# Cross-attention phase: software pipeline deepened from two to three trips, with the context load and transposes split from the layer-norm path, across all engines

A Trainium2 kernel in raw Bass, reviewed for correctness before it was run.

## The reference

~~~python
import numpy as np
import jax
import jax.numpy as jnp
def _softmax(x, axis=-1):
    return jax.nn.softmax(x, axis=axis)
def _gelu(x):
    return jax.nn.gelu(x, approximate=True)
def _silu(x):
    return jax.nn.silu(x)
def _sigmoid(x):
    return jax.nn.sigmoid(x)
def _layernorm(x, axis=-1, eps=1e-05):
    m = jnp.mean(x, axis=axis, keepdims=True)
    v = jnp.var(x, axis=axis, keepdims=True)
    return (x - m) / jnp.sqrt(v + eps)
def _scatter_add(tgt, idx, src, axis=0):
    return tgt.at[idx].add(src)
def _segment_sum(src, seg, n):
    return jax.ops.segment_sum(src, seg, n)
kernel_name = 'mk_decoder_preln_d1_seqx_r4_562931'
def setup_inputs(seed: int=0):
    np.random.seed(seed)
    _w = jnp.asarray
    def _rec_inputs():
        import jax
        import jax.numpy as jnp
        _rk = jax.random.key(seed)
        x = -0.0003929 + 0.9999 * jax.random.normal(jax.random.fold_in(_rk, 1), (16, 256, 256), jnp.float32)
        _lenS = 256 - jax.random.randint(jax.random.fold_in(_rk, 7), (16,), 0, max(1, 256 // 4) + 1, jnp.int32)
        _lenS2 = 256 - jax.random.randint(jax.random.fold_in(_rk, 8), (16,), 0, max(1, 256 // 4) + 1, jnp.int32)
        _ctx_512P = jax.random.normal(jax.random.fold_in(_rk, 11), (16, 16, 128), jnp.float32)
        _ctx_512c = jax.random.dirichlet(jax.random.fold_in(_rk, 511), 0.3 * jnp.ones((16,), jnp.float32), (16, 256))
        _ctx_512t = jnp.einsum('bsk,bkd->bsd', _ctx_512c, _ctx_512P)
        _ctx_512t = _ctx_512t * jax.lax.rsqrt(jnp.mean(jnp.square(_ctx_512t)) + 1e-12) * 0.953939
        ctx_512 = 4.13588e-05 + 0.999923 * (_ctx_512t + 0.3 * jax.random.normal(jax.random.fold_in(_rk, 611), (16, 256, 128), jnp.float32))
        return (x, ctx_512)
    x, ctx_512 = _rec_inputs()
    def _L0_attn_setup():
        import jax, jax.numpy as jnp
        import numpy as np
        EPS = float(np.finfo(np.float32).eps)
        B, S, F_, E, H = (8, 1024, 256, 256, 16)
        HD = E // H
        LAYER = 1
        LAMBDA_INIT = 0.8 - 0.6 * float(np.exp(-0.3 * (LAYER - 1)))
        SCALE = 1.0 / float(np.sqrt(E // 2))
        def _rms(x, g):
            return x * jax.lax.rsqrt(jnp.mean(x * x, axis=-1, keepdims=True) + EPS) * g
        key = jax.random.key(seed)
        ks = jax.random.split(key, 7)
        x = jax.random.normal(ks[0], (B, S, F_), jnp.float32)
        s = 0.02
        Wq = jax.random.normal(ks[1], (E, F_), jnp.float32) * s
        Wk = jax.random.normal(ks[2], (E, F_), jnp.float32) * s
        Wv = jax.random.normal(ks[3], (E, F_), jnp.float32) * s
        W1 = jax.random.normal(ks[4], (E, E), jnp.float32) * s
        W2 = jax.random.normal(ks[5], (E, E), jnp.float32) * s
        lambda_params = jnp.full((4,), 0.8, jnp.float32)
        g1 = jnp.ones((F_,), jnp.float32)
        g2 = jnp.ones((HD,), jnp.float32)
        g3 = jnp.ones((E,), jnp.float32)
        return dict(x=x, Wq=Wq, Wk=Wk, Wv=Wv, lambda_params=lambda_params, g1=g1, g2=g2, g3=g3, W1=W1, W2=W2)
    _L0_attn_all = _L0_attn_setup()
    _L0_attn_in = {k: v for k, v in _L0_attn_all.items() if k in ('Wq', 'Wk', 'Wv', 'lambda_params', 'g1', 'g2', 'g3', 'W1', 'W2')}
    del _L0_attn_all
    def _L0_xattn_setup():
        import jax, jax.numpy as jnp
        import numpy as np
        B, LQ, LK = (8, 512, 512)
        QD, KD, VD = (256, 128, 128)
        key = jax.random.key(seed)
        ks = jax.random.split(key, 9)
        s = 0.02
        return {'query': jax.random.normal(ks[0], (B, LQ, QD), jnp.float32), 'key': jax.random.normal(ks[1], (B, LK, KD), jnp.float32), 'value': jax.random.normal(ks[2], (B, LK, VD), jnp.float32), 'Wq': jax.random.normal(ks[3], (QD, QD), jnp.float32) * s, 'bq': jnp.zeros((QD,), jnp.float32), 'Wk': jax.random.normal(ks[4], (KD, QD), jnp.float32) * s, 'bk': jnp.zeros((QD,), jnp.float32), 'Wv': jax.random.normal(ks[5], (VD, QD), jnp.float32) * s, 'bv': jnp.zeros((QD,), jnp.float32)}
    _L0_xattn_all = _L0_xattn_setup()
    _L0_xattn_in = {k: v for k, v in _L0_xattn_all.items() if k in ('Wq', 'bq', 'Wk', 'bk', 'Wv', 'bv')}
    del _L0_xattn_all
    def _L0_ffn_setup():
        import jax, jax.numpy as jnp
        import numpy as np
        B, S, D_MODEL, D_FF, E, R, TOP_K = (4, 512, 256, 1024, 8, 16, 2)
        key = jax.random.key(seed)
        ks = jax.random.split(key, 9)
        sd = 1.0 / np.sqrt(D_MODEL)
        return {'hidden_states': jax.random.normal(ks[0], (B, S, D_MODEL), jnp.float32), 'wi': jax.random.normal(ks[1], (D_FF, D_MODEL), jnp.float32) * sd, 'bi': jax.random.normal(ks[2], (D_FF,), jnp.float32) * 0.01, 'wo': jax.random.normal(ks[3], (D_MODEL, D_FF), jnp.float32) * (1.0 / np.sqrt(D_FF)), 'bo': jax.random.normal(ks[4], (D_MODEL,), jnp.float32) * 0.01, 'lora_A': jax.random.normal(ks[5], (E, R, D_MODEL), jnp.float32) * sd, 'lora_B': jax.random.normal(ks[6], (E, D_FF, R), jnp.float32) * 0.02, 'gate_w': jax.random.normal(ks[7], (E, D_MODEL), jnp.float32) * sd, 'gate_b': jax.random.normal(ks[8], (E,), jnp.float32) * 0.01}
    _L0_ffn_all = _L0_ffn_setup()
    _L0_ffn_in = {k: v for k, v in _L0_ffn_all.items() if k in ('wi', 'bi', 'wo', 'bo', 'lora_A', 'lora_B', 'gate_w', 'gate_b')}
    del _L0_ffn_all
    return {'x': x, 'ctx_512': ctx_512, 'L0_attn_Wq': _L0_attn_in['Wq'], 'L0_attn_Wk': _L0_attn_in['Wk'], 'L0_attn_Wv': _L0_attn_in['Wv'], 'L0_attn_lambda_params': _L0_attn_in['lambda_params'], 'L0_attn_g1': _L0_attn_in['g1'], 'L0_attn_g2': _L0_attn_in['g2'], 'L0_attn_g3': _L0_attn_in['g3'], 'L0_attn_W1': _L0_attn_in['W1'], 'L0_attn_W2': _L0_attn_in['W2'], 'L0_xattn_Wq': _L0_xattn_in['Wq'], 'L0_xattn_bq': _L0_xattn_in['bq'], 'L0_xattn_Wk': _L0_xattn_in['Wk'], 'L0_xattn_bk': _L0_xattn_in['bk'], 'L0_xattn_Wv': _L0_xattn_in['Wv'], 'L0_xattn_bv': _L0_xattn_in['bv'], 'L0_ffn_wi': _L0_ffn_in['wi'], 'L0_ffn_bi': _L0_ffn_in['bi'], 'L0_ffn_wo': _L0_ffn_in['wo'], 'L0_ffn_bo': _L0_ffn_in['bo'], 'L0_ffn_lora_A': _L0_ffn_in['lora_A'], 'L0_ffn_lora_B': _L0_ffn_in['lora_B'], 'L0_ffn_gate_w': _L0_ffn_in['gate_w'], 'L0_ffn_gate_b': _L0_ffn_in['gate_b']}
def reference(x, ctx_512, L0_attn_Wq, L0_attn_Wk, L0_attn_Wv, L0_attn_lambda_params, L0_attn_g1, L0_attn_g2, L0_attn_g3, L0_attn_W1, L0_attn_W2, L0_xattn_Wq, L0_xattn_bq, L0_xattn_Wk, L0_xattn_bk, L0_xattn_Wv, L0_xattn_bv, L0_ffn_wi, L0_ffn_bi, L0_ffn_wo, L0_ffn_bo, L0_ffn_lora_A, L0_ffn_lora_B, L0_ffn_gate_w, L0_ffn_gate_b):
    import jax
    import jax.numpy as jnp
    def _L0_attn_ref(x, Wq, Wk, Wv, lambda_params, g1, g2, g3, W1, W2):
        import jax, jax.numpy as jnp
        import numpy as np
        EPS = float(np.finfo(np.float32).eps)
        B, S, F_, E, H = (8, 1024, 256, 256, 16)
        HD = E // H
        LAYER = 1
        LAMBDA_INIT = 0.8 - 0.6 * float(np.exp(-0.3 * (LAYER - 1)))
        SCALE = 1.0 / float(np.sqrt(E // 2))
        def _rms(x, g):
            return x * jax.lax.rsqrt(jnp.mean(x * x, axis=-1, keepdims=True) + EPS) * g
        b, s_len, _ = x.shape
        xn = _rms(x, g1)
        Q = jnp.einsum('bsf,ef->bse', xn, Wq).reshape(b, s_len, H, HD)
        K = jnp.einsum('bsf,ef->bse', xn, Wk).reshape(b, s_len, H, HD)
        V = jnp.einsum('bsf,ef->bse', xn, Wv).reshape(b, s_len, H, HD)
        pQ = jax.nn.elu(Q)
        pK = jax.nn.elu(K)
        Q1, Q2 = jnp.split(pQ, 2, axis=-1)
        K1, K2 = jnp.split(pK, 2, axis=-1)
        kv1 = jnp.einsum('bshe,bshd->bsed', K1, V) * SCALE
        kv2 = jnp.einsum('bshe,bshd->bsed', K2, V) * SCALE
        w1 = jnp.einsum('bshe,bsed->bshd', Q1, kv1)
        w2 = jnp.einsum('bshe,bsed->bshd', Q2, kv2)
        lmb = jnp.exp(lambda_params[0] * lambda_params[1]) - jnp.exp(lambda_params[2] * lambda_params[3]) + LAMBDA_INIT
        attn = w1 - lmb * w2
        attn = (1.0 - LAMBDA_INIT) * _rms(attn, g2)
        attn = attn.reshape(b, s_len, E)
        attn = _rms(attn, g3) + attn
        h = jax.nn.gelu(jnp.einsum('bse,fe->bsf', attn, W1), approximate=False)
        out = jnp.einsum('bsf,ef->bse', h, W2) + attn
        return out
    def _L0_xattn_ref(query, key, value, Wq, bq, Wk, bk, Wv, bv):
        import jax, jax.numpy as jnp
        import numpy as np
        B, LQ, LK = (8, 512, 512)
        QD, KD, VD = (256, 128, 128)
        q = jnp.einsum('bld,de->ble', query, Wq) + bq
        k = jnp.einsum('bld,de->ble', key, Wk) + bk
        v = jnp.einsum('bld,de->ble', value, Wv) + bv
        scores = jnp.einsum('bqe,bke->bqk', q, k)
        attn = jax.nn.softmax(scores, axis=-1)
        out = jnp.einsum('bqk,bke->bqe', attn, v)
        return out
    def _L0_ffn_ref(hidden_states, wi, bi, wo, bo, lora_A, lora_B, gate_w, gate_b):
        import jax, jax.numpy as jnp
        import numpy as np
        B, S, D_MODEL, D_FF, E, R, TOP_K = (4, 512, 256, 1024, 8, 16, 2)
        logits = jnp.einsum('bsd,ed->bse', hidden_states, gate_w) + gate_b
        scores = jax.nn.softmax(logits, axis=-1)
        top_v, top_i = jax.lax.top_k(scores, TOP_K)
        val_sum = top_v.sum(axis=-1)
        out = jnp.zeros_like(hidden_states)
        for e in range(E):
            count = (top_i == e).sum(axis=-1).astype(hidden_states.dtype)
            gate = count * val_sum
            inter = jnp.einsum('bsd,fd->bsf', hidden_states, wi) + bi + jnp.einsum('bsr,fr->bsf', jnp.einsum('bsd,rd->bsr', hidden_states, lora_A[e]), lora_B[e])
            h = jax.nn.relu(inter)
            expert_out = jnp.einsum('bsf,df->bsd', h, wo) + bo
            out = out + gate[..., None] * expert_out
        return out
    x = x + _L0_attn_ref(_layernorm(x, axis=-1), L0_attn_Wq, L0_attn_Wk, L0_attn_Wv, L0_attn_lambda_params, L0_attn_g1, L0_attn_g2, L0_attn_g3, L0_attn_W1, L0_attn_W2)
    x = x + _L0_xattn_ref(_layernorm(x, axis=-1), ctx_512, ctx_512, L0_xattn_Wq, L0_xattn_bq, L0_xattn_Wk, L0_xattn_bk, L0_xattn_Wv, L0_xattn_bv)
    x = x + _L0_ffn_ref(_layernorm(x, axis=-1), L0_ffn_wi, L0_ffn_bi, L0_ffn_wo, L0_ffn_bo, L0_ffn_lora_A, L0_ffn_lora_B, L0_ffn_gate_w, L0_ffn_gate_b)
    return x
_drawn_inputs = setup_inputs
def setup_inputs(seed=0):
    import zlib
    import numpy as np
    out = dict(_drawn_inputs(seed))
    spreads = {'L0_attn_lambda_params': (0.800000011920929, 0.2),
     'L0_attn_g1': (1.0, 0.2),
     'L0_attn_g2': (1.0, 0.2),
     'L0_attn_g3': (1.0, 0.2),
     'L0_xattn_bq': (0.0, 0.8),
     'L0_xattn_bk': (0.0, 0.8),
     'L0_xattn_bv': (0.0, 0.1)}
    factors = {'L0_ffn_bi': 8.0,
     'L0_ffn_bo': 8.0,
     'L0_ffn_lora_A': 2.816,
     'L0_ffn_lora_B': 2.797,
     'L0_ffn_gate_b': 8.0}
    for name, (base, spread) in spreads.items():
        noise = np.random.default_rng([zlib.crc32(name.encode()), seed]).standard_normal(out[name].shape)
        drawn = base * np.exp(spread * noise) if base else spread * noise
        out[name] = jnp.asarray(drawn.astype(out[name].dtype))
    for name, factor in factors.items():
        out[name] = (out[name] * factor).astype(out[name].dtype)
    return out
~~~

## The kernel before

This version passed the check below.

Parts that the change does not touch are left out, as marked.

~~~python
from contextlib import ExitStack
import numpy as np
import concourse.bass as bass
from concourse import mybir
F32 = mybir.dt.float32
F32R = mybir.dt.float32r
BF16 = mybir.dt.bfloat16
ALU = mybir.AluOpType
ACT = mybir.ActivationFunctionType
AX_X = mybir.AxisListType.X
P = 128
UNITS = 16
T = 256
TT = T // P
D = 256
KD = D // P
H, HD = 16, 16
GT = P // H
GROUPS = T // GT
C = 128
FF = 1024
FT = FF // P
EX, R = 8, 16
LN_EPS = 1e-5
RMS_EPS = float(np.finfo(np.float32).eps)
LAMBDA_INIT = 0.8 - 0.6 * float(np.exp(-0.3 * (1 - 1)))
HEAD_SCALE = 1.0 / float(np.sqrt(D // 2))
SLOT_FULL = 16 * (UNITS // 2)
class Unit:
    def __init__(self, pair, offset, least):
        self.pair, self.offset = pair, offset
        self.index = 2 * pair + offset
        self.slot = offset % 2
        self.turn = pair + offset // 2
# ... lines 35 to 39 left out
def nth(u, per_unit, k, loops=0):
    return u.index * per_unit + (k + loops * UNITS * per_unit)
def landed(u, dmas=1, loops=0):
    return u.turn * (16 * dmas) + 16 * dmas + loops * SLOT_FULL * dmas
def over_units(eng, units, stages):
    last = max(lag for lag, _ in stages)
    deepest = 4 if last <= 2 else 6
# ... lines 47 to 60 left out
def decoder(nc, x, ctx_512, Wq, Wk, Wv, lam, g1, g2, g3, W1, W2,
            xWq, xbq, xWk, xbk, xWv, xbv, wi, bi, wo, bo, lora_A, lora_B, gate_w, gate_b, out):
    assert x.shape == (UNITS, T, D)
    with ExitStack() as ctx:
        names = set()
        def sb(name, shape, dt=F32, where=ctx):
            return where.enter_context(nc.sbuf_tensor(name, shape, dt))
        def sem(name):
            assert name not in names
            names.add(name)
            return ctx.enter_context(nc.semaphore(name))
        bank = [ctx.enter_context(nc.psum_tensor(f"bank{i}", [P, 512], F32)) for i in range(8)]
# ... lines 73 to 99 left out
        qkv_d = nc.dram_tensor("qkv_scratch", (3, UNITS, T, D), F32).ap()
        w_d = nc.dram_tensor("attn_scratch", (UNITS, T, D), F32).ap()
        x1_d = nc.dram_tensor("x1_scratch", (UNITS, T, D), F32).ap()
        x2_d = nc.dram_tensor("x2_scratch", (UNITS, T, D), F32).ap()
        def tiles(dram):
            return dram.rearrange("u (i p) f -> u p i f", p=P)
        x_t, x1_t, x2_t, out_t, ctx_t = map(tiles, (x, x1_d, x2_d, out, ctx_512))
        with ExitStack() as a:
            n_in = sb("n_in", [P, 2, D], F32, a)
# ... lines 109 to 144 left out
        s_foldlo = sem("fold_lo")
        ln_in = [sem(f"ln_in{i}") for i in range(2)]
        ln_stats, ln_var, ln_ved, ln_rstd = sem("ln_stats"), sem("ln_var"), sem("ln_var_eps"), sem("ln_rstd")
        ln_norm, ln_turned, ln_hi, ln_lo = sem("ln_norm"), sem("ln_turned"), sem("ln_hi"), sem("ln_lo")
# ... lines 149 to 210 left out
        with ExitStack() as a:
            c_x = sb("c_x", [P, 2, TT, D], F32, a)
            c_c = sb("c_c", [P, 2, TT, C], F32, a)
            c_st = sb("c_st", [P, 2, TT, 6], F32, a)
# ... lines 215 to 241 left out
        c_o, c_ohi, c_olo = sem("c_o"), sem("c_ohi"), sem("c_olo")
        c_f, c_yd = sem("c_f"), sem("c_yd")
        with ExitStack() as a:
            borow = sb("borow", [P, D], F32, a)
# ... lines 246 to 294 left out
        EARLY = len(jobs)
# ... lines 296 to 313 left out
        N_EARLY, N_SMALL, N_LATE = 9, 9, 12
        f_chain = sem("f_chain")
        s_passed = sem("waits_passed")
        def apart(eng):
            eng.sem_inc(s_passed, 1)
        def flat(ap):
# ... lines 320 to 326 left out
        def _(sp):
# ... lines 328 to 354 left out
            def load_x(u):
                if u.has(2):
                    sp.wait_ge(ln_norm, nth(u, 1, -1, 0))
                apart(sp)
                sp.dma_start(xin[:, u.slot], x_t[u.index]).then_inc(ln_in[u.slot], 16)
            def store_qkv(u):
                sp.wait_ge(a_fin, nth(u, 2 * 3, 6))
                sp.wait_ge(a_vcopy, nth(u, 1, 1))
                for s in range(3):
                    sp.dma_start(tiles(qkv_d[s])[u.index],
                                 a_out[:, u.slot, :, s * D:(s + 1) * D]).then_inc(a_stored[u.slot], 16)
            over_units(sp, UNITS, [(0, load_x), (2, store_qkv)])
            for i in range(2):
                sp.wait_ge(a_stored[i], 3 * SLOT_FULL)
            def regroup(u, s):
                return qkv_d[s, u.index].rearrange("(g t) (h e) -> t h g e", t=GT, e=HD)
            def load_kv(u):
                if u.has(2):
                    sp.wait_ge(h_part["k"][3], nth(u, 1, -1))
                    sp.wait_ge(h_part["v"][3], nth(u, 1, -1))
                apart(sp)
                for dst, s, landing in ((h_k, 1, h_kin), (h_v, 2, h_vin)):
                    sp.dma_start(dst[:, u.slot].rearrange("p (g e) -> p g e", e=HD), regroup(u, s)).then_inc(landing[u.slot], 16)
            def load_q(u):
                if u.has(2):
                    sp.wait_ge(h_part["q"][3], nth(u, 1, -1))
                apart(sp)
                sp.dma_start(h_q[:, u.slot].rearrange("p (g e) -> p g e", e=HD), regroup(u, 0)).then_inc(h_qin[u.slot], 16)
            def store_w(u):
                sp.wait_ge(h_wd, nth(u, 1, 1))
                apart(sp)
                sp.dma_start(w_d[u.index].rearrange("(g t) (h e) -> t h g e", t=GT, e=HD),
                             h_w[:, :].rearrange("p (g e) -> p g e", e=HD)).then_inc(stored[u.slot], 16)
            def spread_k(u):
                sp.wait_ge(h_part["k"][3], nth(u, 1, 1))
                if u.has(2):
                    apart(sp)
                    sp.wait_ge(h_kv, nth(u, 1, -1))
                apart(sp)
                for t in range(GT):
                    rows = slice(t * H, (t + 1) * H)
                    sp.dma_start(h_kd[rows, u.slot, :, t, :], h_kp[rows]).then_inc(h_kdd[u.slot], 16)
            sp.wait_ge(h_zeroed, 4)
            over_units(sp, UNITS, [(0, load_kv), (0, load_q), (1, spread_k), (4, store_w)])
            for i in range(2):
                sp.wait_ge(stored[i], 1 * SLOT_FULL)
            def load_w(u):
                if u.has(2):
                    sp.wait_ge(m_n1d, nth(u, 1, -1))
                apart(sp)
                sp.dma_start(m_w[:, u.slot], tiles(w_d)[u.index]).then_inc(m_win[u.slot], 16)
            def load_mx(u):
                if u.has(2):
                    sp.wait_ge(m_xad, nth(u, 1, -1))
                apart(sp)
                sp.dma_start(m_x[:, u.slot], x_t[u.index]).then_inc(m_xin[u.slot], 16)
            def store_x1(u):
                sp.wait_ge(m_yd, nth(u, 1, 1))
                apart(sp)
                sp.dma_start(x1_t[u.index], m_y[:, u.slot]).then_inc(stored[u.slot], 16)
            over_units(sp, UNITS, [(0, load_w), (2, load_mx), (4, store_x1)])
            for i in range(2):
                sp.wait_ge(stored[i], 2 * SLOT_FULL)
            def load_xc(u):
                if u.has(2):
                    sp.wait_ge(c_xbd, nth(u, 1, -1))
                    apart(sp)
                    sp.wait_ge(ln_norm, nth(u, 1, -1, 1))
                    apart(sp)
                    sp.wait_ge(c_cnlo, nth(u, 1, -1))
                    apart(sp)
                    sp.wait_ge(c_cturned, nth(u, 1, -1))
                apart(sp)
                sp.dma_start(c_x[:, u.slot], x1_t[u.index]).then_inc(ln_in[u.slot], 16)
                sp.dma_start(c_c[:, u.slot], ctx_t[u.index]).then_inc(c_cin[u.slot], 16)
            def store_x2(u):
                sp.wait_ge(c_yd, nth(u, 2, 2))
                apart(sp)
                sp.dma_start(x2_t[u.index], c_y[:, u.slot]).then_inc(stored[u.slot], 16)
            over_units(sp, UNITS, [(0, load_xc), (2, store_x2)])
            for i in range(2):
                sp.wait_ge(stored[i], 3 * SLOT_FULL)
            sp.dma_start(borow[:, :], bo.rearrange("(a n) -> a n", a=1).broadcast_to([P, D])).then_inc(s_w["small"], 16)
            def load_x2(u):
                if u.has(2):
                    sp.wait_ge(ln_norm, nth(u, 1, -1, 2))
                    apart(sp)
                    sp.wait_ge(f_xbd, nth(u, 1, -1))
                apart(sp)
                sp.dma_start(f_x[:, u.slot], x2_t[u.index]).then_inc(ln_in[u.slot], 16)
            def store_out(u):
                sp.wait_ge(f_yd, nth(u, 2, 2))
                apart(sp)
                sp.dma_start(out_t[u.index], f_y[:, u.slot]).then_inc(stored[u.slot], 16)
            over_units(sp, UNITS, [(0, load_x2), (4, store_out)])
            for i in range(2):
                sp.wait_ge(stored[i], 4 * SLOT_FULL)
        def product(pe, acc, left, right, first=True, last=True, skip=False):
            for n, (a, b) in enumerate(((1, 0), (0, 1), (0, 0))):
                ins = pe.matmul(acc, left(a), right(b), start=first and n == 0, stop=last and n == 2,
                                skip_group_check=skip)
            return ins
        @block.tensor
        def _(pe):
# ... lines 459 to 501 left out
            def project(u):
# ... lines 503 to 519 left out
                ins.then_inc(a_v, 1)
            over_units(pe, UNITS, [(2, project), (1, turn_x)])
            pe.wait_ge(a_elud, 2 * UNITS)
            pe.wait_ge(a_vcopy, UNITS)
            PAIRS = [(2, 0), (0, 2), (1, 1), (1, 0), (0, 1), (0, 0)]
# ... lines 525 to 538 left out
            def heads_out(u):
# ... lines 540 to 543 left out
                grouped(bank[2 + u.slot], h_qd[:, u.slot], h_mp[:, u.slot]).then_inc(h_out, 1)
            over_units(pe, UNITS, [(2, heads_kv), (3, heads_out)])
            pe.wait_ge(h_wd, UNITS)
            def turn_attn(u):
# ... lines 548 to 552 left out
                pe.wait_ge(m_lo, nth(u, 1, 1))
                if u.has(2):
                    pe.wait_ge(m_gelu, nth(u, 1, -1))
                for f in range(KD):
                    for k in range(KD):
                        ins = product(pe, bank[2 + u.slot][:, f * T:(f + 1) * T],
                                      lambda p: w1T[p][:, k, f * P:(f + 1) * P],
                                      lambda p: m_aT[u.slot][p][:, k, :], k == 0, k == KD - 1)
                ins.then_inc(m_h, 1)
            def mixed(u):
                pe.wait_ge(m_glo, nth(u, 1, 1))
                if u.has(2):
                    pe.wait_ge(m_yd, nth(u, 1, -1))
                for i in range(TT):
                    for k in range(KD):
                        ins = product(pe, bank[4 + u.slot][:, i * D:(i + 1) * D],
                                      lambda p: m_hT[u.slot][p][:, k, i * P:(i + 1) * P],
                                      lambda p: w2T[p][:, k, :], k == 0, k == KD - 1)
                ins.then_inc(m_o, 1)
            over_units(pe, UNITS, [(4, hidden), (3, turn_attn), (4, mixed)])
            pe.wait_ge(m_yd, UNITS)
            def turn_cx(u):
                pe.wait_ge(c_cin[u.slot], landed(u))
                if u.has(1):
                    pe.wait_ge(c_clo, nth(u, 1, 0))
                for i in range(TT):
                    ins = pe.transpose(bank[1][:, i * P:(i + 1) * P], c_c[:, u.slot, i, :], identf[:, :])
                ins.then_inc(c_cturned, 1)
                pe.wait_ge(ln_norm, nth(u, 1, 1, 1))
                if u.has(1):
                    pe.wait_ge(ln_lo, nth(u, 1, 0, 1))
                turn(bank[0], c_xn[:, u.slot]).then_inc(ln_turned, 1)
            def queries(u):
                pe.wait_ge(ln_lo, nth(u, 1, 1, 1))
                if u.has(1):
                    pe.wait_ge(c_ulo, nth(u, 1, 0))
                for k in range(KD):
                    ins = product(pe, bank[2][:, 0:T], lambda p: mT[p][:, k, :],
                                  lambda p: c_xT[u.slot][p][:, k, :], k == 0, k == KD - 1)
                ins.then_inc(c_u, 1)
            def scores(u):
                pe.wait_ge(c_ulo, nth(u, 1, 1))
                pe.wait_ge(c_clo, nth(u, 1, 1))
                if u.has(1):
                    pe.wait_ge(c_pd, nth(u, 2, 0))
                for i in range(TT):
                    ins = product(pe, bank[3][:, i * T:(i + 1) * T],
                                  lambda p: c_uT[u.slot][p][:, i * P:(i + 1) * P],
                                  lambda p: c_cT[u.slot][p][:, :])
                ins.then_inc(c_s, 1)
            def turn_p(u):
                pe.wait_ge(c_pd, nth(u, 2, 2))
                if u.has(1):
                    pe.wait_ge(c_plo, nth(u, 1, 0))
                turn(bank[4], c_p).then_inc(c_pturned, 1)
            def value(u):
                pe.wait_ge(c_plo, nth(u, 1, 1))
                pe.wait_ge(c_cnlo, nth(u, 1, 1))
                if u.has(1):
                    pe.wait_ge(c_olo, nth(u, 1, 0))
                for k in range(TT):
                    ins = product(pe, bank[5][:, 0:T], lambda p: c_ch[u.slot][p][:, k, :],
                                  lambda p: c_pT[p][:, k, :], k == 0, k == TT - 1)
                ins.then_inc(c_o, 1)
            def crossed(u):
                pe.wait_ge(c_olo, nth(u, 1, 1))
                if u.has(2):
                    pe.wait_ge(c_yd, nth(u, 2, -2))
                for i in range(TT):
                    ins = product(pe, bank[6 + u.slot][:, i * D:(i + 1) * D],
                                  lambda p: c_oT[p][:, i * P:(i + 1) * P], lambda p: xwv[p][:, :])
                ins.then_inc(c_f, 1)
            over_units(pe, UNITS, [(2, scores), (1, turn_cx), (2, turn_p), (2, value), (1, queries), (2, crossed)])
            pe.wait_ge(c_yd, 2 * UNITS)
            def turn_f(u):
                pe.wait_ge(ln_norm, nth(u, 1, 1, 2))
                if u.has(1):
                    pe.wait_ge(ln_lo, nth(u, 1, 0, 2))
                turn(bank[0], f_xn[:, u.slot]).then_inc(ln_turned, 1)
            def adapters_in(u):
                pe.wait_ge(ln_lo, nth(u, 1, 1, 2))
                if u.has(1):
                    pe.wait_ge(f_ad_, nth(u, 1, 0))
                    pe.wait_ge(f_top1, nth(u, 1, 0))
                for n, w in enumerate((gwT, laT)):
                    for k in range(KD):
                        ins = product(pe, bank[1][:, n * T:(n + 1) * T], lambda p: w[p][:, k, :],
                                      lambda p: f_xT[u.slot][p][:, k, :], k == 0, k == KD - 1)
                ins.then_inc(f_la, 1)
            def turn_logits(u):
                pe.wait_ge(f_lTd, nth(u, 1, 1))
                pe.wait_ge(f_ad_, nth(u, 1, 1))
                for i in range(TT):
                    ins = pe.transpose(bank[1][:, i * P:(i + 1) * P], f_lT[:, i * P:(i + 1) * P], identf[:, :])
# ... lines 647 to 689 left out
            def fed(i):
# ... lines 691 to 700 left out
                return emit
            over_units(pe, UNITS, [(2, adapters_in), (3, hidden_a), (2, turn_logits), (4, fed(0)),
                                   (3, hidden_b), (2, turn_masks), (1, turn_f), (4, fed(1))])
        @block.scalar
        def _(act):
# ... lines 706 to 731 left out
            def a_exps(u):
# ... lines 733 to 743 left out
                act.activation(a_out[:, u.slot, :, 2 * D:3 * D],
                               bank[4 * u.slot + 3][:, :].rearrange("p (i d) -> p i d", i=TT),
                               ACT.Copy).then_inc(a_vcopy, 1)
            over_units(act, UNITS, [(2, a_exps), (1, a_split)])
            for i in range(2):
                act.wait_ge(a_stored[i], 3 * SLOT_FULL)
# ... lines 750 to 779 left out
            def w_copy(u):
# ... lines 781 to 783 left out
                act.activation(h_w[:, :], bank[2 + u.slot][:, :], ACT.Copy).then_inc(h_wd, 1)
            over_units(act, UNITS, [(2, q_parts), (1, kv_parts), (2, q_second), (1, kv_rest), (4, w_copy), (2, m_parts)])
            for i in range(2):
                act.wait_ge(stored[i], 1 * SLOT_FULL)
# ... lines 788 to 804 left out
            def m_gelus(u):
# ... lines 806 to 808 left out
                act.activation(m_g[:, u.slot], bank[2 + u.slot][:, :], ACT.Gelu).then_inc(m_gelu, 1)
            over_units(act, UNITS, [(4, m_gelus), (3, m_split), (2, m_squares3), (0, m_squares)])
            for i in range(2):
                act.wait_ge(stored[i], 2 * SLOT_FULL)
            def c_context(u):
                act.wait_ge(c_cturned, nth(u, 1, 1))
                if u.has(2):
                    act.wait_ge(c_s, nth(u, 1, -1))
                act.activation(c_cT[u.slot][0][:, :], bank[1][:, 0:T], ACT.Copy).then_inc(c_chi, 1)
            def c_split(u):
                act.wait_ge(ln_turned, nth(u, 1, 1, 1))
                if u.has(2):
                    act.wait_ge(c_u, nth(u, 1, -1))
                act.activation(flat(c_xT[u.slot][0][:, :, :]), bank[0][:, :], ACT.Copy).then_inc(ln_hi, 1)
            def c_exps(u):
                act.wait_ge(c_nbd, nth(u, 1, 1))
                if u.has(1):
                    act.wait_ge(c_pturned, nth(u, 1, 0))
                    act.wait_ge(c_invd, nth(u, 1, 0))
                for i in range(TT):
                    act.activation(c_p[:, i], bank[3][:, i * T:(i + 1) * T], ACT.Exp, bias=c_nb[:, i:i + 1],
                                   accum_out=c_sum[:, i:i + 1]).then_inc(c_pd, 1)
            def c_psplit(u):
                act.wait_ge(c_pturned, nth(u, 1, 1))
                if u.has(1):
                    act.wait_ge(c_o, nth(u, 1, 0))
                act.activation(flat(c_pT[0][:, :, :]), bank[4][:, :], ACT.Copy).then_inc(c_phi, 1)
            def c_osplit(u):
                act.wait_ge(c_o, nth(u, 1, 1))
                if u.has(1):
                    act.wait_ge(c_f, nth(u, 1, 0))
                act.activation(c_oT[0][:, :], bank[5][:, 0:T], ACT.Copy).then_inc(c_ohi, 1)
            over_units(act, UNITS, [(1, c_context), (2, c_exps), (1, c_split), (2, c_psplit), (2, c_osplit)])
            for i in range(2):
                act.wait_ge(stored[i], 3 * SLOT_FULL)
            def f_split(u):
                act.wait_ge(ln_turned, nth(u, 1, 1, 2))
                if u.has(2):
                    act.wait_ge(f_base, nth(u, 4, -4))
                act.activation(flat(f_xT[u.slot][0][:, :, :]), bank[0][:, :], ACT.Copy).then_inc(ln_hi, 1)
            def f_adapters(u):
                act.wait_ge(f_la, nth(u, 1, 1))
                if u.has(1):
                    act.wait_ge(f_lturned, nth(u, 1, 0))
                act.activation(f_lT[:, :], bank[1][:, 0:T], ACT.Copy).then_inc(f_lTd, 1)
                if u.has(2):
                    act.wait_ge(f_adm, nth(u, 3, -3))
                act.activation(f_a[:, u.slot], bank[1][:, T:2 * T], ACT.Copy).then_inc(f_ad_, 1)
            def f_exps(u):
                act.wait_ge(f_top1, nth(u, 1, 1))
                if u.has(1):
                    act.wait_ge(f_top2, nth(u, 1, 0))
                act.activation(flat(f_ex[:, :, :]), flat(f_sh[:, :, :]), ACT.Exp).then_inc(f_exd, 1)
            def relus(u, j, ready, out_slot, done, back):
# ... lines 863 to 874 left out
            def relus_b(u):
# ... lines 876 to 879 left out
                relus(u, 3, f_more, f_h2, f_h2d, 0)
            over_units(act, UNITS, [(2, f_adapters), (3, relus_a), (2, f_exps), (3, relus_b), (1, f_split)])
        @block.vector
        def _(dve):
# ... lines 884 to 913 left out
            def moments(u, loops, src, st, mv):
                dve.wait_ge(ln_in[u.slot], landed(u, 1, loops))
                for i in range(TT):
                    ins = dve.bn_stats(st[:, u.slot, i, :], src[:, u.slot, i, :])
                ins.then_inc(ln_stats, 1)
                dve.wait_ge(ln_stats, nth(u, 1, 1, loops))
                apart(dve)
                for i in range(TT):
                    ins = dve.bn_aggr(mv[:, u.slot, i, :], st[:, u.slot, i, :])
# ... lines 923 to 941 left out
            def a_elus(u):
                for i in range(TT):
# ... lines 944 to 946 left out
                    dve.scalar_tensor_tensor(out=a_elu[:, i], in0=bank[4 * u.slot + 1 + i][:, :], scalar=0.0,
                                             in1=a_exp[:, i], op0=ALU.max, op1=ALU.add).then_inc(a_elud, 1)
            over_units(dve, UNITS, [(1, a_moments), (2, a_elus), (1, a_normalise), (1, a_low)])
            for i in range(2):
                dve.wait_ge(a_stored[i], 3 * SLOT_FULL)
# ... lines 952 to 968 left out
            def spread_q(part):
# ... lines 970 to 977 left out
                return emit
            over_units(dve, UNITS, [(2, spread_q(0)), (2, q_part3), (1, k_part3), (2, spread_q(1)), (2, spread_q(2)),
                                    (2, m_rest), (2, m_part3)])
            for i in range(2):
# ... lines 982 to 1027 left out
            def m_residual(u):
# ... lines 1029 to 1032 left out
                dve.tensor_tensor(flat(m_y[:, u.slot]), bank[4 + u.slot][:, :], flat(m_xa[:, u.slot]), ALU.add).then_inc(m_yd, 1)
            over_units(dve, UNITS, [(3, m_third), (3, m_sum), (2, m_heads), (4, m_gsplit), (3, m_low), (3, m_with_x),
                                    (4, m_residual), (0, m_sums)])
            for i in range(2):
                dve.wait_ge(stored[i], 2 * SLOT_FULL)
            def c_moments(u):
                moments(u, 1, c_x, c_st, c_mv)
            def c_normalise(u):
                if u.has(2):
                    dve.wait_ge(ln_turned, nth(u, 1, -1, 1))
                    dve.wait_ge(c_rrd, nth(u, 1, -1))
                normalise(u, 1, c_x, c_mv, c_rs, c_xn)
            def c_constant(u):
                dve.wait_ge(c_rrd, nth(u, 1, 1))
                dve.tensor_reduce(c_r[:, u.slot], c_rr[:, :, :], AX_X, ALU.add).then_inc(c_rd, 1)
            def c_clow(u):
                low(u, c_chi, c_cT[u.slot][0][:, :], c_cT[u.slot][1][:, :], bank[1][:, 0:T], c_clo)
            def c_low(u):
                low(u, ln_hi, flat(c_xT[u.slot][0][:, :, :]), flat(c_xT[u.slot][1][:, :, :]), bank[0][:, :], ln_lo, 1)
            def c_usplit(u):
                dve.wait_ge(c_u, nth(u, 1, 1))
                if u.has(2):
                    dve.wait_ge(c_s, nth(u, 1, -1))
                dve.tensor_scalar(c_uT[u.slot][0][:, :], bank[2][:, 0:T], bqk[:, 0:1], None, ALU.add).then_inc(c_uhi, 1)
                dve.wait_ge(c_uhi, nth(u, 1, 1))
                dve.scalar_tensor_tensor(out=c_uT[u.slot][1][:, :], in0=bank[2][:, 0:T], scalar=bqk[:, 0:1],
                                         in1=c_uT[u.slot][0][:, :].bitcast(F32), op0=ALU.add,
                                         op1=ALU.subtract).then_inc(c_ulo, 1)
            def c_max(u):
                dve.wait_ge(c_s, nth(u, 1, 1))
                dve.tensor_reduce(c_mx[:, :], bank[3][:, :].rearrange("p (i k) -> p i k", i=TT),
                                  AX_X, ALU.max).then_inc(c_mxd, 1)
                dve.wait_ge(c_mxd, nth(u, 1, 1))
                dve.scalar_tensor_tensor(out=c_mr[:, :], in0=c_r[:, u.slot], scalar=bqbk[:, 0:1], in1=c_mx[:, :],
                                         op0=ALU.add, op1=ALU.add).then_inc(c_mrd, 1)
                dve.wait_ge(c_mrd, nth(u, 1, 1))
                if u.has(1):
                    dve.wait_ge(c_pd, nth(u, 2, 0))
                dve.scalar_tensor_tensor(out=c_nb[:, :], in0=c_r[:, u.slot], scalar=bqbk[:, 0:1], in1=c_mr[:, :],
                                         op0=ALU.add, op1=ALU.subtract).then_inc(c_nbd, 1)
            def c_plow(u):
                dve.wait_ge(c_pd, nth(u, 2, 2))
                dve.reciprocal(c_inv[:, :], c_sum[:, :]).then_inc(c_invd, 1)
                low(u, c_phi, flat(c_pT[0][:, :, :]), flat(c_pT[1][:, :, :]), bank[4][:, :], c_plo)
            def c_olow(u):
                low(u, c_ohi, c_oT[0][:, :], c_oT[1][:, :], bank[5][:, 0:T], c_olo)
            def c_residual(u):
                dve.wait_ge(c_f, nth(u, 1, 1))
                dve.wait_ge(c_xbd, nth(u, 1, 1))
                dve.wait_ge(c_invd, nth(u, 1, 1))
                if u.has(2):
                    dve.wait_ge(stored[u.slot], u.turn * 16 + 2 * SLOT_FULL)
                for i in range(TT):
                    dve.scalar_tensor_tensor(out=c_y[:, u.slot, i], in0=bank[6 + u.slot][:, i * D:(i + 1) * D],
                                             scalar=c_inv[:, i:i + 1], in1=c_xb[:, u.slot, i],
                                             op0=ALU.mult, op1=ALU.add).then_inc(c_yd, 1)
            over_units(dve, UNITS, [(1, c_moments), (2, c_max), (1, c_clow), (1, c_normalise), (2, c_plow),
                                    (1, c_low), (2, c_olow), (1, c_usplit), (1, c_constant), (2, c_residual)])
            for i in range(2):
                dve.wait_ge(stored[i], 3 * SLOT_FULL)
            def f_moments(u):
                moments(u, 2, f_x, f_st, f_mv)
            def f_normalise(u):
                if u.has(2):
                    dve.wait_ge(ln_turned, nth(u, 1, -1, 2))
                normalise(u, 2, f_x, f_mv, f_rs, f_xn)
            def f_low(u):
                low(u, ln_hi, flat(f_xT[u.slot][0][:, :, :]), flat(f_xT[u.slot][1][:, :, :]), bank[0][:, :], ln_lo, 2)
            chain = {"n": 0, "sem": f_chain}
            LINKS = 11
            def link(u, ins):
                chain["n"] += 1
                ins.then_inc(chain["sem"], 1)
                dve.wait_ge(chain["sem"], nth(u, LINKS, chain["n"]))
            def f_shift(u):
                chain["n"] = 0
                dve.wait_ge(f_lturned, nth(u, 1, 1))
                link(u, dve.tensor_tensor(f_lg[:, :, :], bank[1][:, 0:TT * P].rearrange("p (i e) -> p i e", i=TT)[:, :, 0:EX],
                                          gbrow[:, :].rearrange("p (o e) -> p o e", o=1).broadcast_to([P, TT, EX]), ALU.add))
# ... lines 1112 to 1184 left out
            def f_residual(i):
# ... lines 1186 to 1195 left out
                return emit
            over_units(dve, UNITS, [(1, f_moments), (3, f_keep), (2, f_shift), (3, hidden_split(0)), (1, f_normalise),
                                    (4, f_residual(0)), (2, f_rank),
                                    (3, hidden_split(1)), (3, hidden_split(2)), (2, f_masked), (3, hidden_split(3)),
                                    (1, f_low), (4, f_residual(1))])
        @block.gpsimd
        def _(pool):
# ... lines 1203 to 1227 left out
            def rstd(u, step_sem, ready, src, scale, add, tmp, out_ap, width, done, loops=0):
                pool.wait_ge(*ready)
                apart(pool)
                pool.tensor_scalar(tmp, src, scale, add, ALU.mult, ALU.add).then_inc(step_sem, 1)
                pool.wait_ge(step_sem, nth(u, 1, 1, loops))
# ... lines 1233 to 1238 left out
            def a_final(u):
                for i in range(TT):
                    pool.wait_ge(a_elud, nth(u, 2, i + 1))
                    if i == 0 and u.has(2):
                        pool.wait_ge(a_stored[u.slot], u.turn * 48)
                    apart(pool)
                    for lo, hi, fac in ((0, P, HEAD_SCALE), (P, D, qfac[:, 0:1]), (D, 2 * D, 1.0)):
                        pool.tensor_scalar(a_out[:, u.slot, i, lo:hi], a_elu[:, i, lo:hi], -1.0, fac,
# ... lines 1247 to 1249 left out
            def h_zero(u):
                if isinstance(u.index, int) and u.index < 4:
                    pool.memset(wide_flat[:, u.index * quarter:(u.index + 1) * quarter], 0.0).then_inc(h_zeroed, 1)
            over_units(pool, UNITS, [(1, a_rstds), (2, a_final), (0, h_zero)])
            for i in range(2):
                pool.wait_ge(a_stored[i], 3 * SLOT_FULL)
# ... lines 1256 to 1267 left out
            def h_qrest(u):
                rest(u, "q", by_e(h_q[:, u.slot]), in_e(h_qp[:, 0]), in_e(h_r[:, 1]))
            over_units(pool, UNITS, [(2, h_qrest), (1, h_rests)])
            for i in range(2):
                pool.wait_ge(stored[i], 1 * SLOT_FULL)
# ... lines 1273 to 1276 left out
            def m_rthird(u):
                if u.has(1):
                    pool.wait_ge(m_t3d, nth(u, 2, 0))
                rstd(u, m_m3d, (m_s3d, nth(u, 2, 2)), m_s3[:, :], 1.0 / D, RMS_EPS, m_m3[:, :], m_r3[:, :], TT, m_r3d)
            over_units(pool, UNITS, [(1, m_rheads), (2, m_rthird)])
            for i in range(2):
                pool.wait_ge(stored[i], 2 * SLOT_FULL)
            def c_rstds(u):
                if u.has(2):
                    pool.wait_ge(ln_norm, nth(u, 1, -1, 1))
                rstd(u, ln_ved, (ln_var, nth(u, 1, 1, 1)), c_mv[:, u.slot, :, 1], 1.0, LN_EPS,
                     c_ve[:, u.slot], c_rs[:, u.slot], TT, ln_rstd, 1)
            def c_natural(u):
                pool.wait_ge(c_cin[u.slot], landed(u))
                if u.has(2):
                    pool.wait_ge(c_o, nth(u, 1, -1))
                hi, lo = (flat(c_ch[u.slot][p][:, :, :]) for p in range(2))
                apart(pool)
                pool.tensor_scalar(hi, flat(c_c[:, u.slot]), 1.0, 0.0, ALU.mult, ALU.add).then_inc(c_cnhi, 1)
                pool.wait_ge(c_cnhi, nth(u, 1, 1))
                pool.tensor_tensor(lo, flat(c_c[:, u.slot]), hi.bitcast(F32), ALU.subtract).then_inc(c_cnlo, 1)
            def c_products(u):
                pool.wait_ge(ln_norm, nth(u, 1, 1, 1))
                if u.has(1):
                    pool.wait_ge(c_rd, nth(u, 1, 0))
                for i in range(TT):
                    ins = pool.tensor_tensor(c_rr[:, i], c_xn[:, u.slot, i], wbkrow[:, :], ALU.mult)
                ins.then_inc(c_rrd, 1)
                if u.has(2):
                    pool.wait_ge(c_yd, nth(u, 2, -2))
                pool.wait_ge(ln_in[u.slot], landed(u, 1, 1))
                for i in range(TT):
                    ins = pool.tensor_tensor(c_xb[:, u.slot, i], c_x[:, u.slot, i], bvrow[:, :], ALU.add)
                ins.then_inc(c_xbd, 1)
            over_units(pool, UNITS, [(1, c_rstds), (1, c_natural), (1, c_products)])
            for i in range(2):
                pool.wait_ge(stored[i], 3 * SLOT_FULL)
            def f_rstds(u):
                if u.has(2):
                    pool.wait_ge(ln_norm, nth(u, 1, -1, 2))
                rstd(u, ln_ved, (ln_var, nth(u, 1, 1, 2)), f_mv[:, u.slot, :, 1], 1.0, LN_EPS,
                     f_ve[:, u.slot], f_rs[:, u.slot], TT, ln_rstd, 2)
            def f_sums(j):
                def emit(u):
                    pool.wait_ge(f_h1d, nth(u, 4, j + 1))
                    pool.wait_ge(f_h2d, nth(u, 4, j + 1))
                    if j >= 2 or u.has(1):
                        pool.wait_ge(f_hlo, nth(u, 4, j - 1))
                    pool.tensor_tensor(f_hs[:, j % 2], f_h1[:, j % 2], f_h2[:, j % 2], ALU.add).then_inc(f_hsd, 1)
                return emit
            def f_bias(u):
                pool.wait_ge(f_top2, nth(u, 1, 1))
                apart(pool)
                for i in range(TT):
                    ins = pool.tensor_scalar(f_bo[:, i], borow[:, :], f_vs2[:, i:i + 1], 0.0, ALU.mult, ALU.add)
                ins.then_inc(f_bod, 1)
                pool.wait_ge(f_bod, nth(u, 1, 1))
                pool.wait_ge(ln_in[u.slot], landed(u, 1, 2))
                if u.has(2):
                    pool.wait_ge(f_yd, nth(u, 2, -2))
                pool.tensor_tensor(flat(f_xb[:, u.slot]), flat(f_bo[:, :, :]), flat(f_x[:, u.slot]), ALU.add).then_inc(f_xbd, 1)
            pool.wait_ge(s_w["small"], 16 * (N_SMALL + 1))
            over_units(pool, UNITS, [(1, f_rstds), (3, f_sums(0)), (3, f_sums(1)), (3, f_sums(2)), (3, f_sums(3)),
                                     (2, f_bias)])
_INS = ["x", "ctx_512", "L0_attn_Wq", "L0_attn_Wk", "L0_attn_Wv", "L0_attn_lambda_params", "L0_attn_g1",
# ... lines 1342 to 1344 left out
def kernel(**inputs):
# ... lines 1346 to 1351 left out
    for name in _INS:
        a = _np.ascontiguousarray(inputs[name])
        arrays[f"in_{name}_dram"] = a
        args.append(nc.dram_tensor(f"in_{name}_dram", a.shape, _mybir.dt.from_np(a.dtype), kind="ExternalInput").ap())
    out = nc.dram_tensor("out_0_dram", (16, 256, 256), _mybir.dt.float32, kind="ExternalOutput").ap()
# ... lines 1357 to 1360 left out
~~~

## The change

The change re-staggers the cross-attention phase so that each unit's layer norm, its queries, scores and exponentials, and the transpose of its probabilities, its value product and residual run in three successive trips. The context load and its transpose become stages of their own, so the layer-norm path no longer waits for context buffers. Each engine's stage list is reordered so that work from three units interleaves and fewer waits stall the queue. One added wait in `c_plow` protects the single `c_inv` buffer, which the previous unit's residual reads.

~~~diff
--- before.py
+++ after.py
@@ -414,25 +414,27 @@
                 sp.dma_start(x1_t[u.index], m_y[:, u.slot]).then_inc(stored[u.slot], 16)
             over_units(sp, UNITS, [(0, load_w), (2, load_mx), (4, store_x1)])
             for i in range(2):
                 sp.wait_ge(stored[i], 2 * SLOT_FULL)
-            def load_xc(u):
+            def load_x1(u):
                 if u.has(2):
                     sp.wait_ge(c_xbd, nth(u, 1, -1))
                     apart(sp)
                     sp.wait_ge(ln_norm, nth(u, 1, -1, 1))
-                    apart(sp)
+                apart(sp)
+                sp.dma_start(c_x[:, u.slot], x1_t[u.index]).then_inc(ln_in[u.slot], 16)
+            def load_context(u):
+                if u.has(2):
                     sp.wait_ge(c_cnlo, nth(u, 1, -1))
                     apart(sp)
                     sp.wait_ge(c_cturned, nth(u, 1, -1))
                 apart(sp)
-                sp.dma_start(c_x[:, u.slot], x1_t[u.index]).then_inc(ln_in[u.slot], 16)
                 sp.dma_start(c_c[:, u.slot], ctx_t[u.index]).then_inc(c_cin[u.slot], 16)
             def store_x2(u):
                 sp.wait_ge(c_yd, nth(u, 2, 2))
                 apart(sp)
                 sp.dma_start(x2_t[u.index], c_y[:, u.slot]).then_inc(stored[u.slot], 16)
-            over_units(sp, UNITS, [(0, load_xc), (2, store_x2)])
+            over_units(sp, UNITS, [(1, load_context), (0, load_x1), (3, store_x2)])
             for i in range(2):
                 sp.wait_ge(stored[i], 3 * SLOT_FULL)
             sp.dma_start(borow[:, :], bo.rearrange("(a n) -> a n", a=1).broadcast_to([P, D])).then_inc(s_w["small"], 16)
             def load_x2(u):
@@ -570,15 +572,16 @@
                                       lambda p: w2T[p][:, k, :], k == 0, k == KD - 1)
                 ins.then_inc(m_o, 1)
             over_units(pe, UNITS, [(4, hidden), (3, turn_attn), (4, mixed)])
             pe.wait_ge(m_yd, UNITS)
-            def turn_cx(u):
+            def turn_context(u):
                 pe.wait_ge(c_cin[u.slot], landed(u))
                 if u.has(1):
                     pe.wait_ge(c_clo, nth(u, 1, 0))
                 for i in range(TT):
                     ins = pe.transpose(bank[1][:, i * P:(i + 1) * P], c_c[:, u.slot, i, :], identf[:, :])
                 ins.then_inc(c_cturned, 1)
+            def turn_cx(u):
                 pe.wait_ge(ln_norm, nth(u, 1, 1, 1))
                 if u.has(1):
                     pe.wait_ge(ln_lo, nth(u, 1, 0, 1))
                 turn(bank[0], c_xn[:, u.slot]).then_inc(ln_turned, 1)
@@ -621,9 +624,10 @@
                 for i in range(TT):
                     ins = product(pe, bank[6 + u.slot][:, i * D:(i + 1) * D],
                                   lambda p: c_oT[p][:, i * P:(i + 1) * P], lambda p: xwv[p][:, :])
                 ins.then_inc(c_f, 1)
-            over_units(pe, UNITS, [(2, scores), (1, turn_cx), (2, turn_p), (2, value), (1, queries), (2, crossed)])
+            over_units(pe, UNITS, [(2, turn_context), (2, queries), (3, turn_p), (2, scores), (3, value),
+                                   (1, turn_cx), (3, crossed)])
             pe.wait_ge(c_yd, 2 * UNITS)
             def turn_f(u):
                 pe.wait_ge(ln_norm, nth(u, 1, 1, 2))
                 if u.has(1):
@@ -837,9 +841,9 @@
                 act.wait_ge(c_o, nth(u, 1, 1))
                 if u.has(1):
                     act.wait_ge(c_f, nth(u, 1, 0))
                 act.activation(c_oT[0][:, :], bank[5][:, 0:T], ACT.Copy).then_inc(c_ohi, 1)
-            over_units(act, UNITS, [(1, c_context), (2, c_exps), (1, c_split), (2, c_psplit), (2, c_osplit)])
+            over_units(act, UNITS, [(2, c_context), (3, c_psplit), (3, c_osplit), (1, c_split), (2, c_exps)])
             for i in range(2):
                 act.wait_ge(stored[i], 3 * SLOT_FULL)
             def f_split(u):
                 act.wait_ge(ln_turned, nth(u, 1, 1, 2))
@@ -1071,8 +1075,10 @@
                 dve.scalar_tensor_tensor(out=c_nb[:, :], in0=c_r[:, u.slot], scalar=bqbk[:, 0:1], in1=c_mr[:, :],
                                          op0=ALU.add, op1=ALU.subtract).then_inc(c_nbd, 1)
             def c_plow(u):
                 dve.wait_ge(c_pd, nth(u, 2, 2))
+                if u.has(1):
+                    dve.wait_ge(c_yd, nth(u, 2, 0))
                 dve.reciprocal(c_inv[:, :], c_sum[:, :]).then_inc(c_invd, 1)
                 low(u, c_phi, flat(c_pT[0][:, :, :]), flat(c_pT[1][:, :, :]), bank[4][:, :], c_plo)
             def c_olow(u):
                 low(u, c_ohi, c_oT[0][:, :], c_oT[1][:, :], bank[5][:, 0:T], c_olo)
@@ -1085,10 +1091,10 @@
                 for i in range(TT):
                     dve.scalar_tensor_tensor(out=c_y[:, u.slot, i], in0=bank[6 + u.slot][:, i * D:(i + 1) * D],
                                              scalar=c_inv[:, i:i + 1], in1=c_xb[:, u.slot, i],
                                              op0=ALU.mult, op1=ALU.add).then_inc(c_yd, 1)
-            over_units(dve, UNITS, [(1, c_moments), (2, c_max), (1, c_clow), (1, c_normalise), (2, c_plow),
-                                    (1, c_low), (2, c_olow), (1, c_usplit), (1, c_constant), (2, c_residual)])
+            over_units(dve, UNITS, [(1, c_moments), (2, c_clow), (2, c_usplit), (3, c_plow), (1, c_normalise),
+                                    (2, c_constant), (2, c_max), (3, c_olow), (1, c_low), (3, c_residual)])
             for i in range(2):
                 dve.wait_ge(stored[i], 3 * SLOT_FULL)
             def f_moments(u):
                 moments(u, 2, f_x, f_st, f_mv)
@@ -1307,9 +1313,9 @@
                 pool.wait_ge(ln_in[u.slot], landed(u, 1, 1))
                 for i in range(TT):
                     ins = pool.tensor_tensor(c_xb[:, u.slot, i], c_x[:, u.slot, i], bvrow[:, :], ALU.add)
                 ins.then_inc(c_xbd, 1)
-            over_units(pool, UNITS, [(1, c_rstds), (1, c_natural), (1, c_products)])
+            over_units(pool, UNITS, [(1, c_rstds), (2, c_products), (2, c_natural)])
             for i in range(2):
                 pool.wait_ge(stored[i], 3 * SLOT_FULL)
             def f_rstds(u):
                 if u.has(2):
~~~

## The check

The check is the build for the chip, then a run in the instruction-level simulator with its race detector on. The run must end, and the outputs must be finite and agree with the reference within bounds. The ways it can end:

A. it passes
B. a data race: two accesses to the same memory (SBUF, PSUM or DRAM) that nothing orders, a PSUM bank conflict among them
C. a semaphore race: a wait that different increments can meet, or an increment or clear that is not ordered with a wait and can change what the wait sees
D. deadlock or hang: instructions wait on each other for ever, whether the build finds the cycle, the simulator stops, or the run times out
E. NaN or inf turns up in an output or on the way
F. wrong values: finite, but they differ from the reference by more than the check allows
G. a read of memory that was never written or still holds another tile's data, or an access out of bounds
H. the build refuses the kernel: no space, an operand or instruction that the hardware rules do not allow, or a check of the builder such as low-precision accumulation
I. the chip stops the program with an error

## The review, before the run

Write trip t with a = t-1, b = t-2, c = t-3. Each engine issues in order:

- SP: load_context(a), load_x1(t), store_x2(c).
- PE: turn_context(b), queries(b), turn_p(c), scores(b), value(c), turn_cx(a), crossed(c).
- ACT: c_context(b), c_psplit(c), c_osplit(c), c_split(a), c_exps(b).
- DVE: c_moments(a), c_clow(b), c_usplit(b), c_plow(c), c_normalise(a), c_constant(b), c_max(b), c_olow(c), c_low(a), c_residual(c).
- Pool: c_rstds(a), c_products(b), c_natural(b).

**Deadlock.** With trip t-1 complete, one valid order is: moments(a), turn_context(b), c_context, c_clow, queries(b), c_usplit, turn_p(c), c_psplit, c_plow, scores(b), value(c), c_osplit, c_rstds(a), c_normalise(a), c_products(b), c_constant(b), c_max(b), c_olow(c), turn_cx(a), c_split(a), c_low(a), crossed(c), c_exps(b), c_residual(c). It respects all five queues.

- Pool's `c_yd` wait, `nth(u, 2, -2)`, names unit t-4, whose residual ran in trip t-1.
- load_x1(t) needs `c_xbd` of b, produced this trip. It lands for c_moments(t) in trip t+1.
- load_context(a) needs unit c's `c_cnlo` and `c_cturned`, both from trip t-1.
- The new `dve.wait_ge(c_yd, nth(u, 2, 0))` needs 2·index increments. c_residual(u-1) has issued both earlier in the same queue.

**PSUM.** Each bank has one producer stage, and that producer waits for its last reader.

- Bank 0 waits `ln_lo`, bank 1 `c_clo`, bank 2 `c_ulo`, bank 4 `c_plo` and bank 5 `c_olo`, each for unit u-1.
- Bank 3 waits `c_pd` at 2·index, so both exps have finished. c_max's read precedes them through `c_nbd`.
- Banks 6 and 7 wait `c_yd` of u-2.
- ACT and DVE read a shared bank in turn, because `low` waits for the high-part semaphore. The Trainium skill, "PSUM — Partial Sum Buffer", makes simultaneous access an error even for two reads.

**Single SBUF buffers.**

- `c_p` and `c_sum`: c_exps waits `c_pturned` and `c_invd` of u-1.
- `c_pT` waits `c_o`, `c_oT` waits `c_f`, `c_rr` waits `c_rd`, and `c_nb` waits `c_pd`.
- `c_inv`: in trip 18, c_plow(15) follows c_residual(14) with no other DVE work between. The added wait orders that pair.

**Double SBUF buffers.**

- `c_x` is reloaded after `c_xbd` and `ln_norm` of u-2. `c_c` is reloaded after `c_cnlo` and `c_cturned` of u-2. Splitting the load leaves each buffer all of its own guards.
- `c_xn` waits `ln_turned` and `c_rrd`; `c_xT` waits `c_u`; `c_cT` and `c_uT` wait `c_s`; `c_ch` waits `c_o`; `c_xb` waits `c_yd`; `c_y` waits `stored`. Every one names u-2, the previous user of the slot.

**Least trusted place.** c_constant(u) now stands directly before c_max(u), which reads `c_r[:, u.slot]` without waiting on `c_rd`. The Trainium skill, "VectorE: DVE Perf Modes", reports stale same-engine reads of this kind.

Here c_max first issues its own `tensor_reduce` and waits `c_mxd`. That increment comes from a later DVE instruction, so c_constant has completed. `moments` depends on the same rule: only the second `bn_stats` increments `ln_stats`, yet `bn_aggr` reads both results. The write of c_constant(u+2) follows c_plow(u), which waited for `c_pd` after c_exps(u) consumed `c_nbd`.

**DMA semaphores.** The Trainium skill, "DMA: Bandwidth & Descriptors", warns about two flights sharing one counter. The next increment of `ln_in[slot]` or `c_cin[slot]` follows the consumers that waited on the current one. store_x2(u+2) follows a residual that waited for unit u's store.

**Trip edges.** Maximum lag 3 selects `deepest` = 6, already used by other phases. The first looped unit at lag 3 is 3, so `has(2)` holds. Pool's lag 2 keeps `deepest` = 4.

**Phase exits.** c_natural(15) now runs last on Pool. value(15) waits its `c_cnlo`, so the final stores still cover all readers before phase f reuses the SBUF.

**Numerics, shapes and space.** No operand, shape, dtype or allocation changes.

A 0.91, B 0.04, C 0.01, D 0.02, E 0.002, F 0.006, G 0.004, H 0.006, I 0.002.

Forecast: A

## The result

The version passed the check.

## An earlier try

An earlier version of this change failed with a data race:

~~~text
RaceCondition: Single-core race (core 0)
WRITE(c_inv) without proper synchronization with prior op READ(c_inv) which is DVE instruction #1135, but this WRITE is only synchronized with DVE instructions through #1134.
Prior Instruction I-8791 : DVE TensorScalarPtr wait:S[stored0]>=368 out=[dt.float32@c_y_set:[[1024, 128], [1, 256]]] in=[dt.float32@bank6_set:[[512, 128], [1, 256]], dt.float32@c_inv_set:[[2, 128], [1, 1]], dt.float32@c_xb_set:[[1024, 128], [1, 256]]] op0=AluOpType.mult reverse0=False op1=AluOpType.add reverse1=False apply_transpose=False is_tensor_scalar_addr=False is_scalar_tensor_tensor=True is_tensor_tensor_scan=False negate_second_output=False  update:S[c_yd]++1
Current Instruction I-8794 : DVE Reciprocal wait:S[c_pd]>=32 out=[dt.float32@c_inv_set:[[2, 128], [1, 2]]] in=[dt.float32@c_sum_set:[[2, 128], [1, 2]]]  update:S[c_invd]++1
~~~

From that version to this one:

~~~diff
--- before.py
+++ after.py
@@ -1070,18 +1070,20 @@
                 dve.scalar_tensor_tensor(out=c_mr[:, :], in0=c_r[:, u.slot], scalar=bqbk[:, 0:1], in1=c_mx[:, :],
                                          op0=ALU.add, op1=ALU.add).then_inc(c_mrd, 1)
                 dve.wait_ge(c_mrd, nth(u, 1, 1))
                 if u.has(1):
                     dve.wait_ge(c_pd, nth(u, 2, 0))
                 dve.scalar_tensor_tensor(out=c_nb[:, :], in0=c_r[:, u.slot], scalar=bqbk[:, 0:1], in1=c_mr[:, :],
                                          op0=ALU.add, op1=ALU.subtract).then_inc(c_nbd, 1)
             def c_plow(u):
                 dve.wait_ge(c_pd, nth(u, 2, 2))
+                if u.has(1):
+                    dve.wait_ge(c_yd, nth(u, 2, 0))
                 dve.reciprocal(c_inv[:, :], c_sum[:, :]).then_inc(c_invd, 1)
                 low(u, c_phi, flat(c_pT[0][:, :, :]), flat(c_pT[1][:, :, :]), bank[4][:, :], c_plo)
             def c_olow(u):
                 low(u, c_ohi, c_oT[0][:, :], c_oT[1][:, :], bank[5][:, 0:T], c_olo)
             def c_residual(u):
                 dve.wait_ge(c_f, nth(u, 1, 1))
                 dve.wait_ge(c_xbd, nth(u, 1, 1))
                 dve.wait_ge(c_invd, nth(u, 1, 1))
                 if u.has(2):
~~~

## Which parts matter

Each of these was run through the same check:

- the change without its part at lines 841 to 1075 (from `over_units(act, UNITS, [(1, c_context), (2, c_exps), (1, c_split), (2,`) of the kernel before: failed with a data race ("RaceCondition: Single-core race (core 0) / WRITE(c_inv) without proper synchronization with prior op READ(c_inv) which is DVE instruction #1135, but this WRITE is only synchronized with DVE instructions through #1134. / Prior Instruction I-8757 : DVE TensorScalarPtr wait:S[stored0]>=368 out=[dt.float32@c_y_set:[[1024, 128], [1, 256]]] in=[dt.float32@bank6_set:[[512, 128], [1, 256]], dt.float32@c_inv_set:[[2, 128], [1, 1]], dt.float32@c_xb_set:[[1024, 128], [1, 256]]] op0=AluOpType.mult reverse0=False op1=AluOpType.add reverse1=False apply_transpose=False")

## Why

**The `c_inv` buffer decides this change.** `c_inv` has one slot. `c_plow` writes it with `dve.reciprocal(c_inv[:, :], c_sum[:, :])`, and both instructions of `c_residual` read it as `scalar=c_inv[:, i:i + 1]`. What must be ordered is the read by unit u-1 before the write by unit u, both on the Vector engine.

The earlier try lacked only the two added lines in `c_plow`, and it raced. The message can be placed by its numbers. `stored0>=368` is `u.turn * 16 + 2 * SLOT_FULL` with `SLOT_FULL` 128, so the turn is 7 in slot 0, which is unit 14. `c_pd>=32` is `nth(u, 2, 2)` for unit 15. At lag 3 these are trips 17 and 18.

Trip 18 has no unit for lag 1 or lag 2, so the Vector queue goes straight from `c_residual(14)` to `c_plow(15)`. In full trips `c_moments` comes between and waits on its own `ln_stats`. In trip 17 `c_usplit(15)` comes between and waits on `c_uhi`. Either wait proves that the earlier residual has finished. Only trip 18 has no such wait.

The kernel before had `(2, c_max)` ahead of `(2, c_plow)`. `c_max(u)` waits on `c_mxd`, raised by a Vector instruction issued after `c_residual(u-1)`, and it runs in every trip that runs `c_plow`. Moving `c_plow` to lag 3 left `c_max` at lag 2 and removed that cover.

The repair is `dve.wait_ge(c_yd, nth(u, 2, 0))`. For unit 15 it asks for 30, which the second increment of `c_residual(14)` reaches. A target one lower would be met by the first residual instruction alone and leave the second read unordered (not run). The wait cannot block for ever, because both increments come from earlier instructions of the same queue.

**The run with a part left out.** Without the part at lines 841 to 1075 the same `c_inv` race appears, again read #1135 against synchronisation through #1134. That part holds both the new Scalar engine order and the new wait. The run therefore does not separate them; the earlier try does, and it points at the wait.

**Queue order between engines.** The Vector queue has `c_plow(c)` before `c_max(b)`, and the Scalar queue has `(3, c_psplit)` before `(2, c_exps)`. Suppose the Scalar queue placed `c_exps(b)` before `c_psplit(c)` at these lags. `c_exps(b)` would wait for `c_nbd` from `c_max(b)`, which stands behind `c_plow(c)`. `c_plow(c)` calls `low(u, c_phi, ...)`, and if that waits for `c_phi`, it would wait for `c_psplit(c)`, which stands behind `c_exps(b)`. That would be a cycle (not run; the body of `low` is left out).

**The split load.** `load_x1` keeps the `c_xbd` and `ln_norm` waits, which cover the readers of `c_x`. `load_context` keeps `c_cnlo` and `c_cturned`, which cover the readers of `c_c`. The `c_xbd` guard moved to `load_context` would let `load_x1` reload its slot early, because `load_context(u)` is issued a trip after `load_x1(u)` (not run).

**`c_r`.** `c_constant` writes it and `c_max` reads it without waiting on `c_rd`. Between them `c_max` issues its own reduction and waits on `c_mxd`.

**Not settled.** The evidence does not show which of the other guards are necessary, nor whether the deeper pipeline is faster. It does not explain why synchronisation reached #1134. That fits the residual's wait on `c_f`, since `crossed` waits on `c_olo` from the Vector engine, but no run tests it.

## On a chip

The pass shows that the simulator found no unordered pair and agreed with the reference; no chip run is shown, so real timing, speed and numerics there remain open. The skill page on the Vector engine that the review cites measures stale same-engine reads after writes, not the write-after-read order at stake in `c_inv`, so whether the earlier try would have gone wrong on a chip is shown by nothing here.

## The review in hindsight

The forecast was right, and the deciding step was: "in trip 18, c_plow(15) follows c_residual(14) with no other DVE work between. The added wait orders that pair." The earlier try failed on exactly that pair, units 14 and 15, and the review placed it in the trip where only lag 3 still has a unit. It also closed the risk that the new wait brings, by noting that both `c_yd` increments come earlier in the same queue.

The explicit order for a full trip, with the notes on the load and `c_yd` waits, argued that no deadlock arises, and the run agreed. The order leaves out `c_natural(b)` and the SP stages; `c_natural(b)` waits on `c_cin` of b and `c_o` of b-2, both issued in trip t-1, and on its own `c_cnhi`.

Another gap is real but harmless. Among other buffers, the lists leave out `c_st`, `c_mv` and `c_rs`. Their stages `c_moments`, `c_rstds` and `c_normalise` all keep lag 1 and their order among themselves, so the change does not disturb them, but the review does not say so. It also does not say why the kernel before needed no such wait: `c_max` at the same lag as `c_plow` supplied the order.

## What to carry to other kernels

When a stage moves to another lag in a software pipeline, list each single-slot buffer with its last reader and next writer, and check the pair in the drain trips, where the stages of shorter lag have dropped out. A wait in a neighbouring stage may have been the only thing that ordered the pair, and it goes when the two stages no longer run in the same trips. As the message here shows for the Vector engine, the race detector does not accept program order alone as ordering a read before a later write, so give the writer a wait on the reader's own semaphore, at the count of the reader's last instruction.
